# A change to a kernel

A Trainium2 kernel in raw Bass. Each change is traced through the code before it is run; then its result is given, and at the end why.

## The inputs

From the reference program:

~~~python
kernel_name = 'mk_conv_attn_hybrid_d2_conv_nhwc768_r4_42ea50'
~~~

The reference program's inputs, by name, type and shape:

~~~text
x: float32 [8, 16, 16, 192]
L0_conv_n1_w: float32 [192]
L0_conv_n1_b: float32 [192]
L0_conv_qkv_w: float32 [192, 576]
L0_conv_qkv_b: float32 [576]
L0_conv_proj_w: float32 [192, 192]
L0_conv_proj_b: float32 [192]
L0_conv_rel_pos_h: float32 [27, 16]
L0_conv_rel_pos_w: float32 [27, 16]
L0_conv_n2_w: float32 [192]
L0_conv_n2_b: float32 [192]
L0_conv_lin1_w: float32 [192, 768]
L0_conv_lin1_b: float32 [768]
L0_conv_lin2_w: float32 [768, 192]
L0_conv_lin2_b: float32 [192]
L1_attn_W_qkv: float32 [192, 576]
L1_attn_b_qkv: float32 [576]
L1_attn_W_out: float32 [192, 192]
L1_attn_b_out: float32 [192]
L1_ffn_phi: float32 [4, 256, 192]
L1_ffn_w1: float32 [4, 192, 768]
L1_ffn_b1: float32 [4, 768]
L1_ffn_w2: float32 [4, 768, 192]
L1_ffn_b2: float32 [4, 192]
~~~

## The kernel

This version passes the check below. Parts that the changes do not touch are left out, as marked.

~~~python
from contextlib import ExitStack
import concourse.bass as bass
from concourse import mybir
P = 128
F32 = mybir.dt.float32
F32R = mybir.dt.float32r
BF16 = mybir.dt.bfloat16
ALU = mybir.AluOpType
ACT = mybir.ActivationFunctionType
AX = mybir.AxisListType
B, H, W, D = 8, 16, 16, 192
T = H * W
TT = T // P
PAIRS = B // 2
NT = 2 * TT
N = NT * P
R1 = D - P
MLP = 4 * D
MC = MLP // P
WS, NH, HD = 14, 12, 16
G, HG = 3, 4
HP = NH // 2
HALF = WS // 2
QT = HALF * WS
QR = HALF * W
EW = W - WS
EREAL = 2 * H * EW
EPAD = WS * WS - EW * EW
EKEYS = EREAL + EPAD
UH = 2
MAIN = 2 * NH // UH
UNITS = MAIN + NH // UH
OUTS = UNITS // 2
V_BANKS = 7, 6, 5
REL_BANKS = (2, 4, 5, 1), (7, 3, 6, 0)
AH, AD = 3, 64
NE, NS = 4, 256
ST = NE * NS // P
CQ, CK, CV = 0, G * P, 2 * G * P
CL1 = CV + D
CA = CL1 + MLP
CAV = CA + 3 * P
CPHI = CA + 3 * D
CW1 = CPHI + NE * NS
WALL = CW1 + NE * MLP
CHUNK = 256
N1, CQB, CKB, N2, L1B = (2 * G + n for n in (0, 4, 6, 8, 12))
E1B = L1B + MC
NCHUNK = WALL // CHUNK
QKV_CHUNKS = -(-CL1 // CHUNK)
QKV = QKV_CHUNKS * CHUNK
A_CHUNKS = CW1 // CHUNK
L2ROW = 96
VB = 7 * HD
EPS = 1e-5
NEG = -1.0e30
def build(nc, x, xe, wall0, wall1, rel, wp, w2a, w2e, bias_cols, bias_rows, b2r, c_ident, c_keys,
          c_border, c_mask, out):
    with ExitStack() as ctx:
        def sb(name, shape, dt=F32):
            return ctx.enter_context(nc.sbuf_tensor(name, shape, dt))
        def sem(name):
            return ctx.enter_context(nc.semaphore(name))
        xres = sb("xres", [P, B * TT, D])
        ws = sb("ws", [P, 4, CW1], F32R)
        with nc.sbuf_tensor("room", [P, 4 * (WALL - CW1)], F32) as room:
            pass
        wx = sb("wx", [P, 4, WALL - CW1], F32R)
        xs = sb("xs", [P, 3, N + P + 4 * QT], F32R)
        ident = sb("ident", [P, P])
# ... lines 71 to 83 left out
        AREA = 16640
        area = sb("area", [P, AREA])
        ps = ctx.enter_context(nc.psum_tensor("ps", [P, 8, 512], F32))
        def views(spec):
            got, at = [], 0
            for shape in spec:
                size = 1
                for n in shape:
                    size *= n
                v = area[:, at:at + size]
                if len(shape) == 2:
                    v = v.rearrange("p (a b) -> p a b", b=shape[1])
                elif len(shape) == 3:
                    v = v.rearrange("p (a b c) -> p a b c", b=shape[1], c=shape[2])
                elif len(shape) == 4:
                    v = v.rearrange("p (a b c d) -> p a b c d", b=shape[1], c=shape[2], d=shape[3])
                got.append(v)
                at += size
            assert at <= AREA, at
            return got
        (qs, qb, ka, kae, pp, pt, xedge) = views([
            (2 * HP, T), (2 * HP, EREAL), (HP, 2, T), (HP, 2, EKEYS), (3, 2 * UH, EKEYS), (2, 2, 512), (D,)])
        ve = room[:, 0:NT * HP * VB].rearrange("p (t a c) -> p t a c", a=HP, c=VB)
        vee = room[:, NT * HP * VB:(NT + 3) * HP * VB].rearrange("p (t a c) -> p t a c", a=HP, c=VB)
        den = room[:, (NT + 3) * HP * VB:(NT + 3) * HP * VB + 2 * N].rearrange("p (u n) -> p u n", u=2)
        at = (NT + 3) * HP * VB + 2 * N
        relt = room[:, at:at + 2 * W * P].rearrange("p (a b) -> p a b", b=P)
        at += 2 * W * P
        pt2 = room[:, at:at + 4 * 512].rearrange("p (a b c) -> p a b c", a=2, b=2)
        pts = pt[:, 0], pt[:, 1], pt2[:, 0], pt2[:, 1]
        first = pp.rearrange("p a b c -> p (a b c)")[:, 0:2 * QKV].rearrange("p (k c) -> p k c", k=2)
        kc, kec = pt[:, 0, 1, 0:T], pt[:, 1, 0, 0:EKEYS]
        qraw = pp.rearrange("p a b c -> p (a b c)")[:, 0:G * N].rearrange("p (g n) -> p g n", g=G)
        (hT, w2l) = views([(MC, N), (MC, D)])
        CAT = MC * N + MC * D
        (_, cqk, cq2, cv, _, cp, cpt, co) = views([
            (CAT,), (2, 2, N), (2, 2, N), (2 * NT, AH, AD + 1), (376,), (2, 3 * P), (2, 3 * P), (NT, D)])
        CU = 2 * AH
        CUNITS = PAIRS * CU
        (dd, dt_, _, ct, bc, w2x, b2row) = views([
            (2, 2, NE * NS), (4, 2, T), (ST * 2,), (ST, N), (N,), (NE * MC, D), (NE, D)])
        yy = area[:, 0:2 * ST * (D + 1)].rearrange("p (b s d) -> p b s d", b=2, d=D + 1)
        hTd = area[:, 2 * ST * (D + 1):2 * ST * (D + 1) + MC * N].rearrange("p (a b) -> p a b", b=N)
        slots = [ws[:, k, 0:NE * 2 * NS] for k in range(3)]
        dstat = sb("dstat", [P, 5, 2 * ST])
        ncm, csum, rcs = (dstat[:, k, :] for k in range(3))
        pm = dstat[:, 3:5, :].rearrange("p a b -> p (a b)").rearrange("p (n s) -> p n s", s=ST)
        nrm, rrs = sb("nrm", [P, NT]), sb("rrs", [P, NT])
        identb = sb("identb", [P, P], BF16)
        maskb = sb("maskb", [P, P], BF16)
        ot0, ot1 = area[:, AREA - 2 * N:AREA - N], area[:, AREA - N:AREA]
        ld_x, ld_w, ld_c, ld_l2, ld_w2, ld_p, ld_e, ld_q, ld_r = (
            sem(n) for n in ("ld_x", "ld_w", "ld_c", "ld_l2", "ld_w2", "ld_p", "ld_e", "ld_q", "ld_r"))
        setup_dve, setup_pool, setup_act, dve_own, pool_own = (
            sem(n) for n in ("setup_dve", "setup_pool", "setup_act", "dve_own", "pool_own"))
        w_split, q_hi, q_lo = (
            sem(n) for n in ("w_split", "q_hi", "q_lo"))
        ln_mv, ln_rstd, ln_xn, ln_tr, ln_tr_e, ln_xt, ln_xt_e, ln_hi, ln_split = (
            sem(n) for n in ("ln_mv", "ln_rstd", "ln_xn", "ln_tr", "ln_tr_e", "ln_xt", "ln_xt_e", "ln_hi", "ln_split"))
        a_q, a_k, a_v, a_qraw, a_ka, a_kb, a_ve, a_kae, a_rel, a_qa = (
            sem(n) for n in ("a_q", "a_k", "a_v", "a_qraw", "a_ka", "a_kb", "a_ve", "a_kae", "a_rel", "a_qa"))
        a_qw, a_qb, a_xw, a_hi = (
            sem(n) for n in ("a_qw", "a_qb", "a_xw", "a_hi"))
        a_s, a_nm, a_p, a_t, a_pta, a_o, a_own, a_on = (
            sem(n) for n in ("a_s", "a_nm", "a_p", "a_t", "a_pta", "a_o", "a_own", "a_on"))
        o_tr, o_td, o_ta, o_proj, o_res = (
            sem(n) for n in ("o_tr", "o_td", "o_ta", "o_proj", "o_res"))
        b_h, b_gelu, b_y, b_res = (
            sem(n) for n in ("b_h", "b_gelu", "b_y", "b_res"))
        c_qk, c_v, c_qt, c_ve, c_s, c_nm, c_p, c_t, c_pt, c_o = (
            sem(n) for n in ("c_qk", "c_v", "c_qt", "c_ve", "c_s", "c_nm", "c_p", "c_t", "c_pt", "c_o"))
        c_own, c_on = (
            sem(n) for n in ("c_own", "c_on"))
        d_l, d_ra, d_rv, d_rt, d_pm, d_nm, d_bt, d_bc, d_cs, d_ce = (
            sem(n) for n in ("d_l", "d_ra", "d_rv", "d_rt", "d_pm", "d_nm", "d_bt", "d_bc", "d_cs", "d_ce"))
        d_ncm, d_dt, d_rc, d_own, d_dn, d_dtr, d_de, d_da = (
            sem(n) for n in ("d_ncm", "d_dt", "d_rc", "d_own", "d_dn", "d_dtr", "d_de", "d_da"))
        d_st, d_sh, d_ss, d_h, d_gelu, d_y, d_ye, d_o, d_res, stored = (
            sem(n) for n in ("d_st", "d_sh", "d_ss", "d_h", "d_gelu", "d_y", "d_ye", "d_o", "d_res", "stored"))
        mm = nc.tensor.matmul
        def product(out_, wcols, xcols, weights_moving=False):
            x0, x1, x2 = xcols
            c0, c1 = wcols
            w_ = ws[:, :, c0:c1] if c0 < CW1 else wx[:, :, c0 - CW1:c1 - CW1]
            pairs = [(w_[:, 0], x0), (w_[:, 1], x0), (w_[:, 0], x1), (w_[:, 2], x2), (w_[:, 3], x2)]
            for n, (wp_, xp_) in enumerate(pairs):
                l, r = (xp_, wp_) if weights_moving else (wp_, xp_)
                last = mm(out_, l, r, start=n == 0, stop=n == len(pairs) - 1)
            return last
        def xcols(a, b):
            return [xs[:, k, a:b] for k in range(3)]
        def scols(a, b):
            return [s[:, a:b] for s in slots]
        def loop(eng, body):
            with eng.Fori(0, PAIRS - 1) as it:
                body(it, True)
            body(PAIRS - 1, False)
        def unit(u):
            if u < MAIN:
                return QR, 2, 2 * QT, u // HP, u % HP
            return P, 1, EKEYS, None, u - MAIN
        def operands(a):
            return a % 2 * G + a // 2
        from_one = dict(pe=(a_v, a_s, b_y, d_st, d_o, d_y, o_proj), dve=(o_res, b_res, a_on, d_res, d_ye, d_ss),
                        act=(b_gelu, d_gelu, a_pta))
        def start_counts(eng, name):
            for s_ in from_one[name]:
                eng.sem_inc(s_, 1)
        def slot_cols(t, b, h):
            return t.rearrange("p (e b s) -> p e b s", e=NE, b=2)[:, 2 * h:2 * h + 2, b, :]
        gate = [sem(f"gate_{n}") for n in ("pe", "dve", "pool")]
        def gated(eng, n):
            eng.sem_inc(gate[n], 1)
        def position_terms(copy, cols, q):
            got = ps[:, REL_BANKS[cols][q], 0:384]
            got = got.rearrange("p (a y k) -> p a y k", k=4, a=2 * G) if cols else \
                got.rearrange("p (k a x) -> p a k x", k=4, a=2 * G)
            for r in range(HG):
                rows = slice(64 * (r % 2) + 32 * cols, 64 * (r % 2) + 32 * cols + 32)
                to = qs[rows, r // 2 * 2 * G:(r // 2 + 1) * 2 * G].rearrange("p a (y x) -> p a y x", x=W)
                to = to[:, :, :, 4 * q:4 * q + 4] if cols else to[:, :, 4 * q:4 * q + 4, :]
                last = copy(to, got[32 * r:32 * r + 32])
            return last
        block = ctx.enter_context(nc.Block())
        @block.sync
        def _(sp):
            sp.dma_start(xres[:, 0:NT, :], x[0:N].rearrange("(t p) d -> p t d", p=P)).then_inc(ld_x, 16)
            sp.dma_start(xedge, xe[0]).then_inc(ld_x, 16)
            for k, wall in enumerate((wall0, wall1)):
                sp.dma_start(first[:, k], wall[:, 0:QKV]).then_inc(ld_q, 16)
            for dst, src in ((ident[:], c_ident), (bcol[:], bias_cols), (brow[:], bias_rows), (kc, c_keys),
# ... lines 215 to 217 left out
            for r in range(HG):
                q = slice(32 * r, 32 * r + 32)
                sp.dma_start(relt[q, :, q], rel[q]).then_inc(ld_p, 16)
            sp.dma_start(xres[:, NT:, :], x[N:].rearrange("(t p) d -> p t d", p=P)).then_inc(ld_r, 16)
# ... lines 222 to 230 left out
            for it in range(PAIRS):
                sp.wait_ge(d_res, 1 + NT * (it + 1))
                sp.dma_start(out[it * N:(it + 1) * N].rearrange("(t p) d -> p t d", p=P),
                             xres[:, it * NT:(it + 1) * NT, :]).then_inc(stored, 16)
            sp.wait_ge(stored, 16 * PAIRS)
        @block.gpsimd
        def _(pool):
            nc.gpsimd.memset(mhalf[:], -0.5).then_inc(setup_pool, 1)
            pool.wait_ge(setup_pool, 1)
            nc.gpsimd.memset(ot1[R1:P, :], 1.0).then_inc(setup_pool, 1)
            pool.wait_ge(setup_pool, 2)
            nc.gpsimd.memset(relt.rearrange("p a b -> p (a b)"), 0.0).then_inc(setup_pool, 1)
            pool.wait_ge(setup_pool, 3)
            def norm_scale(f, tiles, k):
                pool.wait_ge(ln_mv, f + 1)
                gated(pool, 2)
                nc.gpsimd.tensor_scalar(rstd[:, 0:tiles], mv[:, 0:tiles, 1], EPS, 1.0, ALU.add, ALU.mult)\
                    .then_inc(pool_own, 1)
                pool.wait_ge(pool_own, k)
                nc.gpsimd.tensor_tensor(rstd[:, 0:tiles], rstd[:, 0:tiles], mhalf[:, 0:tiles], ALU.pow)\
                    .then_inc(ln_rstd, 1)
            def split_chunk(c, k, experts=False, final=False):
                pool.wait_ge(ld_w, (c - QKV_CHUNKS) * 32 + 32)
                gated(pool, 2)
                to, cols = ws, bass.ds(c * CHUNK, CHUNK)
                if experts:
                    to, cols = wx, bass.ds(c * CHUNK - CW1, CHUNK)
                nc.gpsimd.tensor_copy(to[:, 0, cols], stage[:, 0, :]).then_inc(pool_own, 1)
                nc.gpsimd.tensor_copy(to[:, 2, cols], stage[:, 1, :]).then_inc(pool_own, 1)
# ... lines 260 to 313 left out
            def dispatch_combine(n):
                for s in range(ST):
                    pool.wait_ge(d_rc, n * ST + s + 1)
                    nc.gpsimd.tensor_tensor(dt_[:, s % 4], dt_[:, s % 4],
                                            rcs[:, 2 * s:2 * s + 2].unsqueeze(2).broadcast_to([P, 2, T]), ALU.mult)\
                        .then_inc(d_dn, 1)
                pool.wait_ge(d_bc, n + 1)
                for s in range(ST):
                    nc.gpsimd.tensor_tensor(ct[:, s, :], ct[:, s, :], bc, ALU.add).then_inc(d_cs, 1)
# ... lines 323 to 337 left out
        def _(dve):
            V = nc.vector
            start_counts(dve, "dve")
            def tiles_of(n, tiles):
                return [xres[:, n * NT + j, :] for j in range(NT)] + ([xedge] if tiles > NT else [])
            def front_norm(f, n, tiles, used=()):
                front_stats(f, n, tiles)
                front_scale(f, n, tiles, range(tiles), used)
            def front_stats(f, n, tiles):
                xt_ = tiles_of(n, tiles)
                if tiles > NT:
                    dve.wait_ge(ld_e, 16 * n)
                for j in range(tiles):
                    last = V.bn_stats(st6[:, j, :], xt_[j])
                last.then_inc(dve_own, 1)
                dve.wait_ge(dve_own, f + 1)
                gated(dve, 1)
                for j in range(tiles):
                    last = V.bn_aggr(mv[:, j, :], st6[:, j, :])
                last.then_inc(ln_mv, 1)
# ... lines 358 to 386 left out
            def residual(it, banks, ready, n0, done):
                for b in range(2):
                    dve.wait_ge(ready, 2 * n0 + b + 2)
                    rows = xres[:, bass.ds(it * NT + 2 * b, 2), :]
                    V.tensor_tensor(rows, ps[:, banks[b], 0:2 * D].rearrange("p (t d) -> p t d", d=D), rows,
                                    ALU.add).then_inc(done, 1)
            def heads(v_):
                return v_.rearrange("p a (b c) -> p a b c", c=HD)[:, :, 0:5:4, :]
# ... lines 395 to 438 left out
            def body_a(it, nxt):
# ... lines 440 to 462 left out
                def sums(d):
                    dve.wait_ge(a_o, it * OUTS + d + 1)
                    n = 2 * QR if 2 * d < MAIN else P
                    V.reciprocal(den[:, d % 2, 0:n], ps[:, 6 + d % 2, 0:n]).then_inc(a_own, 1)
# ... lines 467 to 485 left out
                for u in range(UNITS + 6):
                    if u < UNITS:
# ... lines 488 to 492 left out
                        V.tensor_reduce(nm[0:rows, u % 2, 0:UH * parts],
                                        ps[0:rows, b0:b0 + UH, 0:parts * keys].rearrange("p h (t k) -> p h t k", k=keys),
                                        AX.X, ALU.max, negate=True).then_inc(a_nm, 1)
                    if u >= 6 and u % 2 == 0:
                        sums((u - 6) // 2)
# ... lines 498 to 512 left out
            def body_b(it, nxt):
                front_norm(it + (PAIRS + 1), it + 1 if nxt else 0, NT)
                front_split(it + (PAIRS + 1), NT, (b_h, MC * it + MC))
                residual(it, (4, 5), b_y, it, b_res)
# ... lines 517 to 519 left out
            def front_low(f, used):
                for s_, v_ in used:
                    dve.wait_ge(s_, v_)
                dve.wait_ge(ln_xt, 2 * f + 1)
                V.tensor_tensor(xs[:, 1, 0:N], ps[:, 7, :], xs[:, 0, 0:N].bitcast(F32), ALU.subtract).then_inc(ln_hi, 1)
                dve.wait_ge(ln_xt, 2 * f + 2)
                V.tensor_tensor(xs[R1:P, 2, 0:N], ps[R1:P, 6, :], xs[R1:P, 2, 0:N].bitcast(F32), ALU.subtract)\
                    .then_inc(ln_split, 1)
            def values_out(j, b, bank):
                dve.wait_ge(c_v, 2 * j + b + 1)
                for t in range(2):
                    last = V.tensor_tensor(cv[:, j % 2 * NT + 2 * b + t, :, 0:AD],
                                           ps[:, bank, t * D:t * D + D].rearrange("p (h c) -> p h c", c=AD),
                                           brow[:, 1, :].rearrange("p (h c) -> p h c", c=AD), ALU.add)
                last.then_inc(c_ve, 1)
            def maxima(w):
                dve.wait_ge(c_s, w + 1)
                if w >= 4:
                    dve.wait_ge(c_p, w - 3)
                V.reduce_max(cnm[:, w % 4, 0:1], ps[:, w % 3, 0:P], AX.X, negate=True)
                V.reduce_max(cnm[:, w % 4, 1:2], ps[:, w % 3, P:3 * P], AX.X, negate=True).then_inc(c_nm, 1)
            def normal(w):
                it, u = divmod(w, CU)
                b, h = divmod(u, AH)
                dve.wait_ge(c_o, w + 1)
                if it and h == 0:
                    dve.wait_ge(o_tr, 2 * it + b - 1)
                po = ps[:, 5, 0:2 * (AD + 1)].rearrange("p (t c) -> p t c", c=AD + 1)
                V.reciprocal(rs[:, w % 2, 0:2], po[:, :, AD]).then_inc(c_own, 1)
                dve.wait_ge(c_own, w + 1)
                V.tensor_tensor(co[:, 2 * b:2 * b + 2, AD * h:AD * h + AD], po[:, :, 0:AD],
                                rs[:, w % 2, 0:2].unsqueeze(2).broadcast_to([P, 2, AD]), ALU.mult).then_inc(c_on, 1)
            def image_residual(it, b):
                dve.wait_ge(o_proj, 2 * (PAIRS + it) + b + 2)
                rows = xres[:, it * NT + 2 * b:it * NT + 2 * b + 2, :]
                V.tensor_tensor(rows, ps[:, 7, 0:2 * D].rearrange("p (t d) -> p t d", d=D), rows, ALU.add)\
                    .then_inc(o_res, 1)
            def front_of(j):
                return 2 * PAIRS + j, j % PAIRS, NT
# ... lines 559 to 584 left out
            def body_d(it, nxt):
                for s in range(ST + 5):
                    if s < ST:
# ... lines 588 to 591 left out
                        V.tensor_reduce(ncm[:, 2 * s:2 * s + 2], ct[:, s, :].rearrange("p (b t) -> p b t", b=2),
                                        AX.X, ALU.max, negate=True).then_inc(d_ncm, 1)
                    if 2 <= s < ST + 2:
                        v = s - 2
# ... lines 596 to 598 left out
                        V.tensor_reduce(pm[:, :, v], ps[:, 4 + v % 2, :].rearrange("p (n c) -> p n c", c=P),
                                        AX.X, ALU.max).then_inc(d_pm, 1)
                    if s == ST + 1:
                        dve.wait_ge(d_pm, it * ST + ST)
                        V.tensor_reduce(nrm[:], pm, AX.X, ALU.max, negate=True).then_inc(d_nm, 1)
                    if s >= 5 and s % 2 == 0:
                        dve.wait_ge(d_dtr, it * ST + s - 4)
# ... lines 606 to 609 left out
                for h in range(2):
                    for b in range(2):
                        dve.wait_ge(d_sh, it * 4 + 2 * h + b + 1)
                        bank = 4 * h + 2 * b
                        V.tensor_tensor(slot_cols(slots[1], b, h), ps[:, bank, :].rearrange("p (e s) -> p e s", e=2),
                                        slot_cols(slots[0], b, h).bitcast(F32), ALU.subtract)
                        V.tensor_tensor(slot_cols(slots[2], b, h)[R1:P],
                                        ps[R1:P, bank + 1, :].rearrange("p (e s) -> p e s", e=2),
                                        slot_cols(slots[2], b, h)[R1:P].bitcast(F32), ALU.subtract).then_inc(d_ss, 1)
                if nxt:
                    front_norm(it + (3 * PAIRS + 1), it + 1, NT, [(d_st, 1 + 4 * it + 4)])
                for e in range(NE):
                    for b in range(2):
                        dve.wait_ge(d_y, 1 + it * 2 * NE + 2 * e + b + 1)
                        if e + b == 0:
                            V.memset(yy[:, :, :, D:D + 1], 1.0)
                        V.tensor_tensor(yy[:, b, 2 * e:2 * e + 2, 0:D],
                                        ps[:, 4 + b, 0:2 * D].rearrange("p (s d) -> p s d", d=D),
                                        b2row[:, e, :].unsqueeze(1).broadcast_to([P, 2, D]), ALU.add).then_inc(d_ye, 1)
                    if nxt and e == 3:
                        front_split(it + (3 * PAIRS + 1), NT, (d_l, ST * it + ST))
                for k in range(2):
                    dve.wait_ge(d_o, 1 + it * 2 + k + 1)
                    po = ps[:, 6 + k, 0:2 * (D + 1)].rearrange("p (t c) -> p t c", c=D + 1)
                    V.reciprocal(rrs[:, 2 * k:2 * k + 2], po[:, :, D]).then_inc(d_own, 1)
                    dve.wait_ge(d_own, it * 2 + k + 1)
                    for t in range(2):
                        xt_ = xres[:, it * NT + 2 * k + t, :]
                        V.scalar_tensor_tensor(xt_, po[:, t, 0:D], rrs[:, 2 * k + t:2 * k + t + 1], xt_,
                                               ALU.mult, ALU.add).then_inc(d_res, 1)
            loop(dve, body_d)
        @block.scalar
        def _(act):
            A = nc.scalar
            start_counts(act, "act")
            def front_turned(f, tiles, affine):
                for k in range(3 if tiles > NT else 2):
                    front_turned_part(f, affine, k)
            def front_turned_part(f, affine, k):
                def norm(k):
                    if not affine:
                        return {}
                    return dict(scale=bcol[:, affine + k:affine + k + 1], bias=bcol[:, affine + 2 + k:affine + 3 + k])
                if k == 0:
                    act.wait_ge(ln_split, f)
                if k < 2:
                    act.wait_ge(ln_tr, 2 * f + k + 1)
                    A.activation(xt[:, k, 0:N], ps[:, 7, :], ACT.Identity, **norm(k)).then_inc(ln_xt, 1)
                else:
                    act.wait_ge(ln_tr_e, f + 1)
                    for k in range(2):
                        last = A.activation(xt[:, k, N:N + P], ps[:, 7, k * P:k * P + P], ACT.Identity, **norm(k))
                    last.then_inc(ln_xt_e, 1)
# ... lines 663 to 681 left out
            def body_a(it, nxt):
# ... lines 683 to 696 left out
                for u in range(UNITS + 2):
                    if u >= 2:
# ... lines 699 to 702 left out
                        if v >= 4:
                            act.wait_ge(a_o, it * OUTS + v // 2 - 1)
                        A.activation(pts[v % 4][0:half, :, 0:wide], ps[0:half, 4:6, 0:wide], ACT.Copy)\
                            .then_inc(a_pta, 1)
                    if u < UNITS:
# ... lines 708 to 711 left out
                        for k in range(UH * parts):
                            c0 = k % parts * keys
                            last = A.activation(pp[0:rows, u % 3, k, 0:keys],
                                                ps[0:rows, UH * (u % 2) + k // parts, c0:c0 + keys],
                                                ACT.Exp, bias=nm[0:rows, u % 2, k:k + 1])
                        last.then_inc(a_p, 1)
# ... lines 718 to 721 left out
            def body_b(it, nxt):
                act.wait_ge(b_y, 1 + it * 2)
                for m in range(MC):
                    act.wait_ge(b_h, it * MC + m + 1)
                    A.activation(hT[:, m, :], ps[:, m % 4, :], ACT.Gelu, bias=bcol[:, L1B + m:L1B + m + 1])\
                        .then_inc(b_gelu, 1)
                front_turned(it + (PAIRS + 1), NT, N2 if nxt else 0)
            loop(act, body_b)
            def keys_out(j, k, bank):
                act.wait_ge(c_qk, 3 * j + k + 1)
                if j >= 2:
                    act.wait_ge(c_s, CU * (j - 1))
                if k == 0:
                    A.activation(cqk[:, j % 2, 0, :], ps[:, bank, :], ACT.Identity, scale=AD ** -0.5,
                                 bias=bcol[:, CQB:CQB + 1]).then_inc(c_qt, 1)
                elif k == 1:
                    A.activation(cqk[:, j % 2, 1, :], ps[:, bank, :], ACT.Identity, bias=bcol[:, CKB:CKB + 1])\
                        .then_inc(c_qt, 1)
                else:
                    A.activation(cq2[0:AD, j % 2, 0, :], ps[0:AD, bank, :], ACT.Identity, scale=AD ** -0.5,
                                 bias=bcol[0:AD, CQB + 1:CQB + 2])
                    A.activation(cq2[0:AD, j % 2, 1, :], ps[AD:P, bank, :], ACT.Identity, bias=bcol[AD:P, CKB + 1:CKB + 2])\
                        .then_inc(c_qt, 1)
            def exponentials(w):
                act.wait_ge(c_nm, w + 1)
                if w >= 2:
                    act.wait_ge(c_t, w - 1)
                A.activation(cp[:, w % 2, 0:P], ps[:, w % 3, 0:P], ACT.Exp, bias=cnm[:, w % 4, 0:1])
                A.activation(cp[:, w % 2, P:3 * P], ps[:, w % 3, P:3 * P], ACT.Exp, bias=cnm[:, w % 4, 1:2])\
                    .then_inc(c_p, 1)
            def turned_out(w):
                act.wait_ge(c_t, w + 1)
                if w >= 2:
                    act.wait_ge(c_o, w - 1)
                A.activation(cpt[:, w % 2, :], ps[:, 3 + w % 2, 0:3 * P], ACT.Copy).then_inc(c_pt, 1)
            def front_high(f, k, last_v):
                if k == 0:
                    act.wait_ge(c_v, last_v)
                act.wait_ge(ln_tr, 2 * f + k + 1)
                A.activation(xs[:, 2 * k, 0:N], ps[:, 7 - k, :], ACT.Copy).then_inc(ln_xt, 1)
            def image_out(it, b):
                act.wait_ge(o_tr, 2 * it + b + 1)
                if it:
                    act.wait_ge(o_proj, 2 * (PAIRS + it - 1) + b + 2)
                A.activation(ot0[:, T * b:T * b + T], ps[:, 7, 0:T], ACT.Copy)
                A.activation(ot1[0:R1, T * b:T * b + T], ps[0:R1, 7, T:2 * T], ACT.Copy).then_inc(o_ta, 1)
            for k in range(3):
                keys_out(0, k, (6, 7, 2)[k])
# ... lines 770 to 773 left out
                if w + 1 < CUNITS:
                    exponentials(w + 1)
                if turn:
                    front_high(2 * PAIRS + it + 1, 0, 2 * it + 2)
                if more and u in (2, 3):
                    keys_out(it + 1, 2 * u - 4, 6)
                turned_out(w)
                if turn:
                    front_high(2 * PAIRS + it + 1, 1, 2 * it + 2)
                if more and u == 2:
                    keys_out(it + 1, 1, 7)
                if u == 1 and it:
                    image_out(it - 1, 1)
                if u == 4:
                    image_out(it, 0)
            image_out(PAIRS - 1, 1)
            def body_d(it, nxt):
                for s in range(ST + 4):
                    if s < ST and s % 2 == 0:
                        act.wait_ge(d_l, it * ST + s + 1)
                        A.activation(ct[:, s, :], ps[:, s % 4, :], ACT.Copy).then_inc(d_ra, 1)
                    if 1 <= s <= ST:
                        v = s - 1
                        act.wait_ge(d_ncm, it * ST + v + 1)
                        if v >= 4:
                            act.wait_ge(d_dtr, it * ST + v - 3)
                        for b in range(2):
                            last = A.activation(dt_[:, v % 4, b, :], ct[:, v, b * T:b * T + T], ACT.Exp,
                                                bias=ncm[:, 2 * v + b:2 * v + b + 1],
                                                accum_out=csum[:, 2 * v + b:2 * v + b + 1])
                        last.then_inc(d_dt, 1)
                    if s >= 5 and s % 2:
                        act.wait_ge(d_dtr, it * ST + s - 4)
                        A.activation(dd[:, :, :, (s - 5) * P:(s - 4) * P],
                                     ps[:, 6, :].rearrange("p (b j c) -> p b j c", b=2, c=P), ACT.Copy)\
                            .then_inc(d_da, 1)
                for h in range(2):
                    for b in range(2):
                        act.wait_ge(d_st, 1 + it * 4 + 2 * h + b + 1)
                        bank = 4 * h + 2 * b
                        A.activation(slot_cols(slots[0], b, h), ps[:, bank, :].rearrange("p (e s) -> p e s", e=2), ACT.Copy)
                        A.activation(slot_cols(slots[2], b, h), ps[:, bank + 1, :].rearrange("p (e s) -> p e s", e=2),
                                     ACT.Copy).then_inc(d_sh, 1)
                for e in range(NE):
                    if nxt and e in (1, 2):
                        front_turned_part(it + (3 * PAIRS + 1), 0, e - 1)
                    act.wait_ge(d_y, 1 + it * 2 * NE + 2 * e)
                    for m in range(MC):
                        act.wait_ge(d_h, it * NE * MC + e * MC + m + 1)
                        A.activation(hTd[:, m, :], ps[:, (e * MC + m) % 4, :], ACT.Gelu_apprx_tanh,
                                     bias=bcol[:, E1B + e * MC + m:E1B + e * MC + m + 1]).then_inc(d_gelu, 1)
                for s in range(ST):
                    act.wait_ge(d_cs, it * ST + s + 1)
                    A.activation(ct[:, s, :], ct[:, s, :], ACT.Exp).then_inc(d_ce, 1)
            loop(act, body_d)
        @block.tensor
        def _(pe):
            tr = nc.tensor.transpose
            start_counts(pe, "pe")
            def front_turn(f, tiles):
                for k in range(3 if tiles > NT else 2):
                    front_turn_part(f, k)
            def front_turn_part(f, k, *free):
                if k == 0:
                    pe.wait_ge(ln_xn, f + 1)
                    for s_, v_ in free:
                        pe.wait_ge(s_, v_)
                pe.wait_ge(ln_xt, 2 * f + k)
                if k < 2:
                    for j in range(NT):
                        last = tr(ps[:, 7, j * P:j * P + P], xn[:, j, k * P:k * P + P], ident[:])
                    last.then_inc(ln_tr, 1)
                else:
                    for k in range(2):
                        last = tr(ps[:, 7, k * P:k * P + P], xn[:, NT, k * P:k * P + P], ident[:])
                    last.then_inc(ln_tr_e, 1)
            pe.wait_ge(ld_c, 16 * 6)
            front_turn(0, NT + 1)
            pe.wait_ge(ld_p, 16 * HG)
            pe.wait_ge(q_hi, 1)
            pe.wait_ge(q_lo, 1)
            def scores_full(u, i, h):
                for t in range(2):
                    for k in range(UH):
                        q = slice(64 * k, 64 * k + 64)
                        keys = ka[q, operands(h), i, :].rearrange("p (y x) -> p y x", x=W)[:, 0:WS, 0:WS]
                        last = mm(ps[0:QR, UH * (u % 2) + k, 2 * QT * t:2 * QT * t + 2 * QT],
                                  qs[q, 2 * operands(h) + i, QR * t:QR * t + QR], keys, start=True, stop=True)
                return last
            def scores_border(u, h):
                for i in range(2):
                    for k in range(UH):
                        q = slice(64 * k, 64 * k + 64)
                        last = mm(ps[64 * i:64 * i + 64, UH * (u % 2) + k, 0:EKEYS],
                                  qb[q, 2 * operands(h) + i, :], kae[q, operands(h), i, :], start=True, stop=True)
                return last
            def values(d, n):
                rows, parts, keys, i, h = unit(2 * d)
                at, vc = n * parts * rows, slice(n * 3 * HD, n * 3 * HD + 4 * HD)
                for k in range(2) if parts == 2 else ((2, 0, 1), (0, 1, 2))[n]:
                    for p in range(2):
                        o, turned = ps[64 * p:64 * p + 64, 6 + d % 2, :], pts[(2 * d + p) % 4]
                        if parts == 2:
                            last = mm(o[:, 0:2 * QR], ve[0:QT, 2 * i + k, h + p, vc], turned[0:QT, k, at:at + 2 * QR],
                                      start=n + k == 0, stop=n + k == 2)
                        elif k == 2:
                            last = mm(o[:, 0:P], vee[:, 2, h + p, vc], turned[:, 1, at:at + P], start=n == 0, stop=n == 1)
                        else:
                            part = slice(64 * k, 64 * k + 64)
                            last = mm(o[:, part], vee[:, k, h + p, vc], turned[:, 0, at + 64 * k:at + 64 * k + 64],
                                      start=False, stop=False)
                return last
            def queries(g):
                product(ps[:, g, :], (CQ + g * P, CQ + g * P + P), xcols(0, N)).then_inc(a_q, 1)
            def keys_of(g):
                product(ps[:, 3 + g, :], (CK + g * P, CK + g * P + P), xcols(0, N)).then_inc(a_k, 1)
            def body_a(it, nxt):
                pe.wait_ge(o_res, 1 + it * 2)
                pe.wait_ge(a_qraw, it * G + 3)
                gated(pe, 0)
                q4 = qraw.rearrange("p g (i t) -> p (g i) t", i=2)
                for step in range(4):
# ... lines 896 to 900 left out
                    if step:
                        gated(pe, 0)
                    for k in range(4):
                        at = 4 * step + k
                        for cols in range(2):
                            rows = q4.rearrange("p a (y x) -> p a y x", x=W)
                            to = ps[:, REL_BANKS[cols][step], 0:384]
                            to = to.rearrange("p (a y k) -> p k a y", k=4, a=2 * G)[:, k] if cols else \
                                to[:, 96 * k:96 * k + 96]
                            last = mm(to, relt[:, W * cols + at, :],
                                      rows[:, :, :, at] if cols else rows[:, :, at, :], start=True, stop=True)
                    last.then_inc(a_rel, 1)
                pe.wait_ge(a_xw, it * 3 + 3)
                for i in range(2):
                    pe.wait_ge(a_qw, it * 4 + 1 + 2 * i)
                    gated(pe, 0)
                    for t in range(2):
                        at = N + P + (2 * i + t) * QT
                        last = product(ps[0:QT, V_BANKS[i], t * D:t * D + D], (CV, CV + D), xcols(at, at + QT), True)
                    last.then_inc(a_v, 1)
                pe.wait_ge(a_qa, it * 4 + 3)
                gated(pe, 0)
                product(ps[:, V_BANKS[2], 0:D], (CV, CV + D), xcols(N, N + P), True).then_inc(a_v, 1)
                base = it * UNITS
                for u in range(UNITS + 4):
# ... lines 926 to 981 left out
            def project(which, banks):
                for j in range(NT):
                    dst = ps[:, banks[j // 2], (j % 2) * D:(j % 2) * D + D]
                    mm(dst, ot0[:, j * P:j * P + P], wproj[:, which, 0, :], start=True, stop=False)
                    last = mm(dst, ot1[0:R1 + 1, j * P:j * P + P], wproj[0:R1 + 1, which, 1, :], start=False, stop=True)
                    if j % 2:
                        last.then_inc(o_proj, 1)
# ... lines 989 to 1000 left out
            def body_b(it, nxt):
                pe.wait_ge(ln_split, it + (PAIRS + 1))
                for m in range(MC):
                    pe.wait_ge(b_gelu, 1 + it * MC + max(0, m - 3))
                    product(ps[:, m % 4, :], (CL1 + m * P, CL1 + m * P + P), xcols(0, N)).then_inc(b_h, 1)
                front_turn_part(it + (PAIRS + 1), 0)
                pe.wait_ge(ld_l2, 16)
# ... lines 1008 to 1020 left out
            loop(pe, body_b)
            def keys(j, k, bank):
                product(ps[:, bank, :], (CA + k * P, CA + k * P + P), xcols(0, N)).then_inc(c_qk, 1)
            def image_values(b, bank):
                for t in range(2):
                    at = (2 * b + t) * P
                    last = product(ps[:, bank, t * D:t * D + D], (CAV, CAV + D), xcols(at, at + P), True)
                last.then_inc(c_v, 1)
            def scores(w):
# ... lines 1030 to 1044 left out
                mm(bank[:, P:3 * P], q[:, t0 + P:t0 + T], k[:, t0:t0 + T], start=True, stop=False)
                mm(bank[:, 2 * P:3 * P], identb[:], maskb[:], start=False, stop=True).then_inc(c_s, 1)
            def turning(w):
                if w < 2:
                    pe.wait_ge(c_ve, w + 1)
                else:
                    pe.wait_ge(c_pt, w - 1)
                pe.wait_ge(c_p, w + 1)
                for k in range(3):
                    last = tr(ps[:, 3 + w % 2, k * P:k * P + P], cp[:, w % 2, k * P:k * P + P], ident[:])
                last.then_inc(c_t, 1)
# ... lines 1056 to 1068 left out
            def image_turn(it, b):
                pe.wait_ge(c_on, CU * it + AH * b + AH)
                for t in range(2):
                    tr(ps[:, 7, t * P:t * P + P], co[:, 2 * b + t, 0:P], ident[:])
                for t in range(2):
                    last = tr(ps[0:R1, 7, T + t * P:T + t * P + P], co[:, 2 * b + t, P:D], ident[:])
                last.then_inc(o_tr, 1)
            def image_project(it, b):
                pe.wait_ge(o_ta, 2 * it + b + 1)
                for j in (2 * b, 2 * b + 1):
                    dst = ps[:, 7, (j % 2) * D:(j % 2) * D + D]
                    mm(dst, ot0[:, j * P:j * P + P], wproj[:, 1, 0, :], start=True, stop=False)
                    last = mm(dst, ot1[0:R1 + 1, j * P:j * P + P], wproj[0:R1 + 1, 1, 1, :], start=False, stop=True)
                last.then_inc(o_proj, 1)
            def next_turn(f, k):
                for n in range(NT):
                    last = tr(ps[:, 7 - k, n * P:n * P + P], xn[:, n, k * P:k * P + P], ident[:])
                last.then_inc(ln_tr, 1)
# ... lines 1087 to 1149 left out
            def body_d(it, nxt):
                pe.wait_ge(ln_split, it + (3 * PAIRS + 1))
                def to_slots(b, h):
                    for part in range(2):
                        for j in range(2):
                            last = mm(ps[:, 4 * h + 2 * b + part, :], xn[:, 2 * b + j, part * P:part * P + P],
                                      dd[:, b, j, 512 * h:512 * h + 512], start=j == 0, stop=j == 1)
                    last.then_inc(d_st, 1)
                for s in range(ST + 4):
                    if s < ST:
                        if s >= 4:
                            pe.wait_ge(d_rv if s % 2 else d_ra, it * 4 + s // 2 - 1)
                        product(ps[:, s % 4, :], (CPHI + s * P, CPHI + s * P + P), xcols(0, N)).then_inc(d_l, 1)
                    if 1 <= s <= ST:
                        v = s - 1
                        pe.wait_ge(d_rv if v % 2 else d_ra, it * 4 + v // 2 + 1)
                        if v >= 2:
                            pe.wait_ge(d_pm, it * ST + v - 1)
                        for n in range(NT):
                            last = tr(ps[:, 4 + v % 2, n * P:n * P + P], ct[:, v, n * P:n * P + P], ident[:])
                        last.then_inc(d_rt, 1)
                    if s >= 4:
                        v = s - 4
                        if v == 0:
                            pe.wait_ge(o_res, 1 + 4 * PAIRS)
                            pe.wait_ge(d_res, 1 + it * NT)
                        pe.wait_ge(d_dn, it * ST + v + 1)
                        if v >= 2:
                            pe.wait_ge(d_de if v % 2 else d_da, it * 4 + v // 2)
                        for n in range(NT):
                            last = tr(ps[:, 6 + v % 2, n * P:n * P + P],
                                      dt_[:, v % 4, n // 2, n % 2 * P:n % 2 * P + P], ident[:])
                        last.then_inc(d_dtr, 1)
                    if s in (ST, ST + 1):
                        if s == ST:
                            pe.wait_ge(d_de, it * 4 + 2)
                            pe.wait_ge(d_da, it * 4 + 2)
                            gated(pe, 0)
                        to_slots(s - ST, 0)
                pe.wait_ge(d_nm, it + 1)
                for n in range(NT):
                    last = tr(ps[:, 4, n * P:n * P + P], nrm[:, n:n + 1].broadcast_to([P, P]), ident[:])
                last.then_inc(d_bt, 1)
                pe.wait_ge(d_bc, it + 1)
                pe.wait_ge(d_de, it * 4 + 4)
                pe.wait_ge(d_da, it * 4 + 4)
                gated(pe, 0)
                for b in range(2):
                    to_slots(b, 1)
                pe.wait_ge(ld_w2, 32)
                pe.wait_ge(w_split, NCHUNK - QKV_CHUNKS)
                pe.wait_ge(d_ss, 1 + it * 4 + 2)
                for e in range(NE):
                    for m in range(MC):
                        if e == 0 and m == 2:
                            pe.wait_ge(d_ss, 1 + it * 4 + 4)
                        pe.wait_ge(d_gelu, 1 + it * NE * MC + max(0, e * MC + m - 3))
                        product(ps[:, (e * MC + m) % 4, :], (CW1 + (e * MC + m) * P, CW1 + (e * MC + m) * P + P),
                                scols(512 * e, 512 * e + 512)).then_inc(d_h, 1)
                    pe.wait_ge(d_gelu, 1 + it * NE * MC + e * MC + MC - 1)
                    pe.wait_ge(d_ye, 1 + it * 2 * NE + 2 * e)
                    for b in range(2):
                        for s in range(2):
                            for m in range(MC):
                                if b + s == 0 and m == MC - 1:
                                    pe.wait_ge(d_gelu, 1 + it * NE * MC + e * MC + MC)
                                last = mm(ps[:, 4 + b, s * D:s * D + D], hTd[:, m, b * T + s * P:b * T + s * P + P],
                                          w2x[:, e * MC + m, :], start=m == 0, stop=m == MC - 1)
                        last.then_inc(d_y, 1)
                    if nxt and e < 2:
                        front_turn_part(it + (3 * PAIRS + 1), e)
                pe.wait_ge(d_ye, 1 + it * 2 * NE + 2 * NE - 2)
                for n in range(NT):
                    for s in range(ST):
                        if n == 0:
                            pe.wait_ge(d_ce, it * ST + s + 1)
                        if n == 0 and s == ST - 2:
                            pe.wait_ge(d_ye, 1 + it * 2 * NE + 2 * NE)
                        last = mm(ps[:, 6 + n // 2, (n % 2) * (D + 1):(n % 2 + 1) * (D + 1)], ct[:, s, n * P:n * P + P],
                                  yy[:, n // 2, s, :], start=s == 0, stop=s == ST - 1)
                    if n % 2:
                        last.then_inc(d_o, 1)
            loop(pe, body_d)
INPUTS = ("x", "xe", "wall0", "wall1", "rel", "wp", "w2a", "w2e", "bias_cols", "bias_rows", "b2r", "c_ident", "c_keys",
          "c_border", "c_mask")
def lay_out(v):
    import numpy as np
    f = np.float32
    v = {k.replace("L0_conv_", "c_").replace("L1_attn_", "a_").replace("L1_ffn_", "f_"): np.asarray(a)
         for k, a in v.items()}
    x = v["x"]
    border = np.concatenate([x[:, :, WS:W].reshape(B, -1, D), x[:, WS:H].reshape(B, -1, D)], 1)
    def spread(w):
        out = np.zeros((w.shape[0], G, HG, 32), f)
        out[..., 0:HD] = w.reshape(-1, G, HG, HD)
        return out.reshape(w.shape[0], G * P)
    qkv, aq = v["c_qkv_w"], v["a_W_qkv"]
    wall = np.concatenate([
        spread(qkv[:, 0:D]), spread(qkv[:, D:2 * D]), qkv[:, 2 * D:], v["c_lin1_w"],
        aq[:, 0:P], aq[:, D:D + P], aq[:, P:D], aq[:, D + P:2 * D], aq[:, 2 * D:],
        v["f_phi"].reshape(NE * NS, D).T, v["f_w1"].transpose(1, 0, 2).reshape(D, NE * MLP)], 1)
    rel = np.zeros((HG, 32, 2, W, 32), f)
    for c in range(HD):
        rel[:, c, 0, :, c] = 1
    for y in range(W):
        for k in range(WS):
            rel[:, 0:HD, 0, y, HD + k] = v["c_rel_pos_h"][y % WS - k + WS - 1]
            rel[:, 0:HD, 1, y, HD + k] = v["c_rel_pos_w"][y % WS - k + WS - 1]
        rel[:, HD, :, y, 30 + (y >= WS)] = 1
    wp = np.zeros((P, 2, 2, D), f)
    for n, (w, b) in enumerate(((v["c_proj_w"], v["c_proj_b"]), (v["a_W_out"], v["a_b_out"]))):
        wp[:, n, 0], wp[0:R1, n, 1], wp[R1, n, 1] = w[0:P], w[P:], b
    wp[L2ROW, 0, 1] = v["c_lin2_b"]
    cols = np.zeros((P, 48), f)
# ... lines 1264 to 1266 left out
    cols[:, G:2 * G] = spread(cb[None, D:2 * D]).reshape(G, P).T
    for at, w, b in ((N1, v["c_n1_w"], v["c_n1_b"]), (N2, v["c_n2_w"], v["c_n2_b"])):
        cols[:, at], cols[:, at + 1] = w[0:P], np.concatenate([w[P:], w[P:]])
        cols[:, at + 2], cols[:, at + 3] = b[0:P], np.concatenate([b[P:], b[P:]])
    cols[:, CQB], cols[0:AD, CQB + 1] = ab[0:P], ab[P:D]
    cols[:, CKB], cols[AD:P, CKB + 1] = ab[D:D + P], ab[D + P:2 * D]
    cols[:, L1B:L1B + MC] = v["c_lin1_b"].reshape(MC, P).T
    cols[:, E1B:E1B + NE * MC] = v["f_b1"].reshape(NE * MC, P).T
    rows = np.concatenate([cb[None, 2 * D:], ab[None, 2 * D:], v["f_b2"]])
    def key(y, xx, y0=0, y1=0, x0=0, x1=0):
        got = np.zeros((2, 64), f)
        got[:, HD + y % WS] = got[:, 32 + HD + xx % WS] = 1
        got[:, 30], got[:, 31], got[:, 62], got[:, 63] = y0 * NEG, y1 * NEG, x0 * NEG, x1 * NEG
        return got.reshape(P)
    def real(y, xx):
        if y < WS and xx < WS:
            return key(y, xx)
        return key(y, xx, y0=y >= WS, y1=y < WS, x0=xx >= WS, x1=xx < WS)
# ... lines 1285 to 1290 left out
    got = dict(
        x=x.reshape(B * T, D), xe=border.reshape(PAIRS, P, D), wall0=wall[0:P],
        wall1=np.concatenate([wall[P:], wall[P:]]),
        rel=rel.reshape(P, 2 * W, 32), wp=wp, w2a=v["c_lin2_w"].reshape(MC, P, D).transpose(1, 0, 2),
        w2e=v["f_w2"].reshape(NE * MC, P, D).transpose(1, 0, 2), bias_cols=cols,
        bias_rows=np.broadcast_to(rows[None, 0:2], (P, 2, D)), b2r=np.broadcast_to(rows[None, 2:], (P, NE, D)),
        c_ident=np.eye(P, dtype=f),
        c_keys=ckeys, c_border=cborder, c_mask=mask)
    return {k: np.ascontiguousarray(a) for k, a in got.items()}
def kernel(**inputs):
    import concourse.bacc as bacc
    from concourse.bass_utils import run_bass_kernel_spmd
    laid = lay_out(inputs)
    nc = bacc.Bacc("TRN2", target_bir_lowering=False, num_devices=1)
    args = {k: nc.dram_tensor("in_" + k, laid[k].shape, F32, kind="ExternalInput").ap() for k in INPUTS}
    out = nc.dram_tensor("out", (B * T, D), F32, kind="ExternalOutput").ap()
    build(nc, **args, out=out)
    r = run_bass_kernel_spmd(nc, [{"in_" + k: laid[k] for k in INPUTS}], core_ids=[0])
    return r.results[0]["out"].reshape(B, H, W, D)
~~~

## The check

Each version is built for the chip and then run in the instruction-level simulator with its race detector on. The run must end, and the outputs must be finite and agree with the reference within bounds. A version can fail by a data race, a semaphore race, a deadlock, NaN or inf, wrong values, a read of memory that it has not written, or a refusal by the build. The simulator fills memory that was never written with NaN and refuses most reads of bytes that still belong to an earlier tile.

## Change 1, to the kernel above

~~~diff
--- before.py
+++ after.py
@@ -125,6 +125,7 @@
         yy = area[:, 0:2 * ST * (D + 1)].rearrange("p (b s d) -> p b s d", b=2, d=D + 1)
         hTd = area[:, 2 * ST * (D + 1):2 * ST * (D + 1) + MC * N].rearrange("p (a b) -> p a b", b=N)
         slots = [ws[:, k, 0:NE * 2 * NS] for k in range(3)]
+        slots_again = ws[:, 3, 0:NE * 2 * NS]
         dstat = sb("dstat", [P, 5, 2 * ST])
         ncm, csum, rcs = (dstat[:, k, :] for k in range(3))
         pm = dstat[:, 3:5, :].rearrange("p a b -> p (a b)").rearrange("p (n s) -> p n s", s=ST)
@@ -813,7 +814,9 @@
                         bank = 4 * h + 2 * b
                         A.activation(slot_cols(slots[0], b, h), ps[:, bank, :].rearrange("p (e s) -> p e s", e=2), ACT.Copy)
                         A.activation(slot_cols(slots[2], b, h), ps[:, bank + 1, :].rearrange("p (e s) -> p e s", e=2),
-                                     ACT.Copy).then_inc(d_sh, 1)
+                                     ACT.Copy)
+                        A.activation(slot_cols(slots_again, b, h)[R1:P],
+                                     ps[R1:P, bank + 1, :].rearrange("p (e s) -> p e s", e=2), ACT.Copy).then_inc(d_sh, 1)
                 for e in range(NE):
                     if nxt and e in (1, 2):
                         front_turned_part(it + (3 * PAIRS + 1), 0, e - 1)
@@ -1199,20 +1202,31 @@
                 pe.wait_ge(ld_w2, 32)
                 pe.wait_ge(w_split, NCHUNK - QKV_CHUNKS)
                 pe.wait_ge(d_ss, 1 + it * 4 + 2)
+                def hidden(e, m):
+                    if e == 0 and m == 2:
+                        pe.wait_ge(d_ss, 1 + it * 4 + 4)
+                        gated(pe, 0)
+                    c0, c1 = 512 * e, 512 * e + 512
+                    pe.wait_ge(d_gelu, 1 + it * NE * MC + max(0, e * MC + m - 2))
+                    gated(pe, 0)
+                    for n in range(2):
+                        bank, at = ps[:, (e * MC + m + n) % 4, :], (e * MC + m + n) * P
+                        for w_, x_ in ((0, 0), (1, 0), (0, 1), (2, 2)):
+                            mm(bank, wx[:, w_, at:at + P], slots[x_][:, c0:c1], start=w_ + x_ == 0, stop=False)
+                    for n, rows in enumerate((slice(0, R1), slice(R1, P))):
+                        bank, at = ps[:, (e * MC + m + n) % 4, :], (e * MC + m + n) * P
+                        x_ = slots_again if n else slots[2]
+                        mm(bank, wx[rows, 3, at:at + P], x_[rows, c0:c1], start=False, stop=True).then_inc(d_h, 1)
                 for e in range(NE):
-                    for m in range(MC):
-                        if e == 0 and m == 2:
-                            pe.wait_ge(d_ss, 1 + it * 4 + 4)
-                        pe.wait_ge(d_gelu, 1 + it * NE * MC + max(0, e * MC + m - 3))
-                        product(ps[:, (e * MC + m) % 4, :], (CW1 + (e * MC + m) * P, CW1 + (e * MC + m) * P + P),
-                                scols(512 * e, 512 * e + 512)).then_inc(d_h, 1)
-                    pe.wait_ge(d_gelu, 1 + it * NE * MC + e * MC + MC - 1)
+                    for m in range(0, MC, 2):
+                        hidden(e, m)
                     pe.wait_ge(d_ye, 1 + it * 2 * NE + 2 * e)
                     for b in range(2):
                         for s in range(2):
                             for m in range(MC):
-                                if b + s == 0 and m == MC - 1:
-                                    pe.wait_ge(d_gelu, 1 + it * NE * MC + e * MC + MC)
+                                if b + s == 0 and m >= 2:
+                                    pe.wait_ge(d_gelu, 1 + it * NE * MC + e * MC + m + 1)
+                                    gated(pe, 0)
                                 last = mm(ps[:, 4 + b, s * D:s * D + D], hTd[:, m, b * T + s * P:b * T + s * P + P],
                                           w2x[:, e * MC + m, :], start=m == 0, stop=m == MC - 1)
                         last.then_inc(d_y, 1)
~~~

### Trace

1. The diff, in order.
- `slots_again = ws[:, 3, 0:NE * 2 * NS]` names columns 0 to 2047 of plane 3 of `ws`.
- The ACT slot loop gains a third `A.activation` into `slot_cols(slots_again, b, h)[R1:P]` from `ps[R1:P, bank + 1, :]`. The `d_sh` increment moves to it.
- PE gains `hidden(e, m)`, which handles two hidden chunks in two banks of 0..3. It waits on `d_gelu` and `d_ss`, increments `d_h`, and replaces each chunk's fifth full-height product with one 64-row one.
- The m loop steps by 2, and the wait for `e * MC + MC - 1` goes. The second product now waits for each m from 2 on. Several `gated(pe, 0)` calls are added.

2. Does `slots_again` overlay live weights? The constants give CV = 768, CL1 = 960, CA = 960+768 = 1728, CPHI = 1728+576 = 2304 and CW1 = 2304+1024 = 3328. The new slice ends at 2048. In body_d the only `ws` weights read are CPHI onward, 2304 to 3327, and expert weights come from `wx`. Columns below 2304 serve QKV, lin1 and attention, in earlier phases. ACT writes only after `act.wait_ge(d_st, 1 + it * 4 + 2 * h + b + 1)`, and that PE increment comes after every earlier PE product. TensorE matmuls complete in program order, so those reads are over. `room` overlays `wx`, not `ws`. No overlap with live data.

3. What about the rewrite at the next trip? ACT's write in trip it+1 waits for `d_st` of that trip, issued by PE after all `hidden` calls of trip it. The last read of `slots_again` is older than that increment, so the write is ordered.

4. Are the new bytes ready before PE reads them? DVE does `dve.wait_ge(d_sh, it * 4 + 2 * h + b + 1)` and then increments `d_ss`. The `d_sh` increment sits on the last of three activations on a strict FIFO engine. PE waits `d_ss >= 1 + 4it + 2` before e = 0, covering h = 0, which is experts 0 and 1. It waits for `1 + 4it + 4` at e = 0, m = 2, before experts 2 and 3. Columns 512e to 512e+511 match the `(e b s)` layout of `slot_cols`. Rows R1:P are the only rows read from `slots_again`, by `rows = slice(R1, P)`, and they are the ones written.

5. Can the third ACT read collide with DVE on `bank + 1`? DVE waits for `d_sh`, which now fires after that read. PE's next writes to banks 0..3 follow `d_ss` 2, and those to banks 4 and 5 follow `d_ss` 4, required in `hidden(0, 2)`. Both come after the read.

6. Are the operands legal? The activation has 64 partitions from 64 on both sides, shape (2, 256), and an F32R output like its neighbour. In `hidden`, `wx[rows, 3, at:at + P]` and `x_[rows, c0:c1]` start at the same partition, 0 or 64, with output 128×512 in one bank. The index `at` is (e*6+m+n)*128, at most 23*128 = 2944, ending at 3072 = NE*MLP, the width of `wx`. Row tiles of 64 already appear in `scores_full`, though the F32R dtype there is not shown to be the same. Nothing in the Trainium skill's tile-position rules refuses these.

7. Do the row tiles clash in PSUM? The Trainium skill's PSUM page warns about different row tiles writing one bank at once. Here rows 0:64 write bank i%4 and rows 64:128 write bank (i+1)%4. For i = 0 these are banks 0 and 1, for i = 2 banks 2 and 3, for i = 22 banks 2 and 3. The neighbouring writes to the same bank are full-height. Each bank gets one `start`, at `w_ + x_ == 0`, so open groups never share a bank.

8. Is the arithmetic the same? The old pairs were w0x0, w1x0, w0x1, w2x2, w3x2. The first four stay. In x2, rows 0:64 hold the high part and rows 64:128 the remainder, since DVE subtracts in `[R1:P]`. For n = 0, w3 rows 0:64 times the high part gives low times high, and the tiny low-times-low term is dropped. For n = 1, w3 rows 64:128 are used with a rounded copy of `ps[R1:P, bank + 1]`. `wall1=np.concatenate([wall[P:], wall[P:]])` duplicates the weight rows, so those rows should hold the same low part. The line writing plane 3 in `split_chunk` is left out. The visible copy `to[:, 2, cols]` covers all partitions, and the old product read plane 3 on all 128, so those bytes are written. The PSUM duplicate follows the same scheme as the old w2x2 term, which needs rows 64:128 to repeat the features. No printed line contradicts the value.

9. Do the bank waits suffice? With i = 6e+m, bank (i+1)%4 was last used by chunk i-3, needing i-2 gelus. The wait is `max(0, e * MC + m - 2)` plus the start count 1. For i = 4 two gelus free banks 0 and 1. For i = 6 four gelus free banks 2 and 3. For i = 22 twenty gelus cover chunks 18 and 19. All exact.

10. What did the removed wait protect? The second product at m = 0, 1 needs gelus up to 6e+2. `hidden(e, 4)` waits for precisely 6e+4-2 = 6e+2. At m = 2..5 the wait is 6e+m+1, so 6e+6 by the end. In the last expert that is 24, so banks 0..3 are also free for the next trip's `d_l` products. Later b, s passes follow on the same queue.

11. Is there a cycle? ACT for expert e waits `d_y >= 1 + 8it + 2e`, and PE issues those before `hidden(e, 0)`, which needs only 6e-2 gelus of earlier experts. `hidden(e, 4)` needs the first two gelus of e, whose `d_h` came from `hidden(e, 0)`. The wait at m = 2 in the second product needs chunk 6e+2, issued by `hidden(e, 2)`. Front turning at e < 2 keeps its place against ACT's e = 1, 2. `hTd[:, m, :]` is still rewritten only after that `d_y` wait. No cycle closes.

12. Are the increments sound? `d_h` gets one for n = 0 then one for n = 1, in chunk order, and matmuls complete in order even across row tiles. Per trip that is 24, as ACT expects. The `gate` increments come from one engine, and no printed line waits on them.

13. No fault was found. The riskiest access is PE's read of `slots_again`, closed by ACT's moved `d_sh` through DVE to `d_ss`. Remaining doubt lies in the unseen low split of `wx[R1:P, 3]` and in F32R at 64 rows. The forecast is a pass.

Verdict before the run: it passes the check (chance of passing: 84 in 100).

### Result

The version passed the check. It also gave the right result on a Trainium2 chip.

## Why change 1 passed

A near version failed with a data race:

~~~text
PsumBankConflict: PSUM bank conflict (core 0): DVE READ(ps) and the earlier Activation READ(ps) both use PSUM bank 1, partitions 64-95, and nothing orders them: the earlier instruction is Activation instruction #625 and engine DVE is only synchronized with Activation instructions through #624.
Prior Instruction I-2968 : ACT Activation out=[dt.float32r@ws_set+861952:[[13312, 64], [512, 2], [1, 256]]] in=[dt.float32@ps_set+262656:[[4096, 64], [1, 512]], 0, 1, 0] func=ActivationFunctionType.Copy  update:S[d_sa]++1
[cut]
~~~

From that version to this one:

~~~diff
--- before.py
+++ after.py
@@ -160,6 +160,6 @@
         d_ncm, d_dt, d_rc, d_own, d_dn, d_dtr, d_de, d_da = (
             sem(n) for n in ("d_ncm", "d_dt", "d_rc", "d_own", "d_dn", "d_dtr", "d_de", "d_da"))
-        d_st, d_sh, d_ss, d_h, d_gelu, d_y, d_ye, d_o, d_res, stored, d_sa = (
-            sem(n) for n in ("d_st", "d_sh", "d_ss", "d_h", "d_gelu", "d_y", "d_ye", "d_o", "d_res", "stored", "d_sa"))
+        d_st, d_sh, d_ss, d_h, d_gelu, d_y, d_ye, d_o, d_res, stored = (
+            sem(n) for n in ("d_st", "d_sh", "d_ss", "d_h", "d_gelu", "d_y", "d_ye", "d_o", "d_res", "stored"))
         mm = nc.tensor.matmul
         def product(out_, wcols, xcols, weights_moving=False):
@@ -815,7 +815,7 @@
                         A.activation(slot_cols(slots[0], b, h), ps[:, bank, :].rearrange("p (e s) -> p e s", e=2), ACT.Copy)
                         A.activation(slot_cols(slots[2], b, h), ps[:, bank + 1, :].rearrange("p (e s) -> p e s", e=2),
-                                     ACT.Copy).then_inc(d_sh, 1)
+                                     ACT.Copy)
                         A.activation(slot_cols(slots_again, b, h)[R1:P],
-                                     ps[R1:P, bank + 1, :].rearrange("p (e s) -> p e s", e=2), ACT.Copy).then_inc(d_sa, 1)
+                                     ps[R1:P, bank + 1, :].rearrange("p (e s) -> p e s", e=2), ACT.Copy).then_inc(d_sh, 1)
                 for e in range(NE):
                     if nxt and e in (1, 2):
@@ -1204,10 +1204,6 @@
                 pe.wait_ge(d_ss, 1 + it * 4 + 2)
                 def hidden(e, m):
-                    if e == 0 and m == 0:
-                        pe.wait_ge(d_sa, it * 4 + 2)
-                        gated(pe, 0)
                     if e == 0 and m == 2:
                         pe.wait_ge(d_ss, 1 + it * 4 + 4)
-                        pe.wait_ge(d_sa, it * 4 + 4)
                         gated(pe, 0)
                     c0, c1 = 512 * e, 512 * e + 512
@@ -1229,5 +1225,5 @@
                         for s in range(2):
                             for m in range(MC):
-                                if b + s == 0 and m >= MC - 3:
+                                if b + s == 0 and m >= 2:
                                     pe.wait_ge(d_gelu, 1 + it * NE * MC + e * MC + m + 1)
                                     gated(pe, 0)
~~~

The easiest break was the new third ACT read of `ps[R1:P, bank + 1, :]`. DVE reads the same bank and partitions in `V.tensor_tensor(slot_cols(slots[2], b, h)[R1:P], ...)`, right after `dve.wait_ge(d_sh, it * 4 + 2 * h + b + 1)`. The rule comes from the message and from the Trainium skill's PSUM page: two engines may not access one bank and quadrant unordered, reads against reads included.

In the near version `d_sa` sat on the third activation. The line without an increment now, the `slots[2]` copy, carried `d_sh` there. Only PE waited for `d_sa`, so DVE was ordered through the second copy alone. The message fits: DVE is synchronized through Activation #624, and the unordered read is #625, which updates `d_sa`. Bank 1, partitions 64-95 is `bank + 1` for h = 0, b = 0.

Here `.then_inc(d_sh, 1)` sits on the third activation. ACT is strict FIFO, so one DVE wait covers all three reads, and `d_ss` carries the write of `slots_again` on to PE. That makes the `d_sa` waits in `hidden` unnecessary. The kernel before the change had no third read, so `d_sh` on the second copy was enough there.

The trace in hindsight. The forecast was right. Step 5 decided it, asking about exactly the DVE collision on `bank + 1` and closing it with the moved `d_sh`; step 4 closed the path to PE. The counts recompute: CW1 = 3328, last chunk ending at 3072, 20 gelus before i = 22, 24 `d_h` per trip. Step 8 rested on left-out lines of `split_chunk` for plane 3, and step 6 left F32R at 64 rows open. The simulator pass settles both there, and the chip's right result settles them for the chip.

To carry over. When an ACT read of a PSUM bank is added after the instruction that signals another engine using that bank and quadrant, check that the other engine's wait covers the last read too, even if both only read.
